# A change to a kernel

A Trainium2 kernel in raw Bass. Each change is traced through the code before it is run; then its result is given, and at the end why.

## The inputs

From the reference program:

~~~python
kernel_name = 'mk_conv_preact_d4_conv_nchw32_f53d75'
~~~

The reference program's inputs, by name, type and shape:

~~~text
x: float32 [8, 32, 256, 256]
L0_conv_w1: float32 [32, 32, 3, 3]
L0_conv_b1: float32 [32]
L0_conv_g1: float32 [32]
L0_conv_beta1: float32 [32]
L0_conv_w2: float32 [32, 32, 3, 3]
L0_conv_b2: float32 [32]
L0_conv_g2: float32 [32]
L0_conv_beta2: float32 [32]
L1_conv_t_grid: float32 [1, 256]
L1_conv_x_grid: float32 [1, 256]
L1_conv_wp1r: float32 [32, 32, 4]
L1_conv_wp1i: float32 [32, 32, 4]
L1_conv_wp2r: float32 [32, 32, 4]
L1_conv_wp2i: float32 [32, 32, 4]
L1_conv_wrr: float32 [32, 32, 4, 4]
L1_conv_wri: float32 [32, 32, 4, 4]
L2_conv_pn_g: float32 [32]
L2_conv_pn_b: float32 [32]
L2_conv_k1_ln_g: float32 [16]
L2_conv_k1_ln_b: float32 [16]
L2_conv_k1_ws: float32 [16, 128]
L2_conv_k1_wb: float32 [16, 16]
L2_conv_k1_bb: float32 [16]
L2_conv_k2_ln_g: float32 [16]
L2_conv_k2_ln_b: float32 [16]
L2_conv_k2_ws: float32 [16, 128]
L2_conv_k2_wb: float32 [16, 16]
L2_conv_k2_bb: float32 [16]
L2_conv_k3_ln_g: float32 [32]
L2_conv_k3_ln_b: float32 [32]
L2_conv_k3_ws: float32 [32, 256]
L2_conv_k3_wb: float32 [32, 32]
L2_conv_k3_bb: float32 [32]
L2_conv_k4_ln_g: float32 [32]
L2_conv_k4_ln_b: float32 [32]
L2_conv_k4_ws: float32 [32, 256]
L2_conv_k4_wb: float32 [32, 32]
L2_conv_k4_bb: float32 [32]
~~~

## The kernel

This version passes the check below. Parts that the changes do not touch are left out, as marked.

~~~python
from contextlib import ExitStack
import numpy as np
import concourse.bass as bass
from concourse import mybir
F32 = mybir.dt.float32
F32R = mybir.dt.float32r
I32 = mybir.dt.int32
ALU = mybir.AluOpType
ACT = mybir.ActivationFunctionType
P = 128
QUAD = 32
IMAGES, CH, ROWS, COLS = 8, 32, 256, 256
GROUP = P // CH
HALVES = IMAGES // GROUP
BAND = 8
BANDS = ROWS // BAND
TILE = BAND * COLS
BANK = 512
# ... lines 19 to 27 left out
def pipeline(eng, count, stages):
    deep = max(lag for lag, _ in stages)
    for t in range(deep + 1):
        for lag, step in stages:
            if t >= lag:
                step(t - lag)
    with eng.Fori(deep + 1, count) as t:
        for lag, step in stages:
            step(t - lag)
    for t in range(count, count + deep):
        for lag, step in stages:
            if t - lag < count:
                step(t - lag)
def pipeline_by_two(eng, count, stages):
    deep = max(lag for lag, _ in stages)
    first = deep + 2 - deep % 2
    def round_(number, parity):
        for lag, step in stages:
# ... lines 46 to 54 left out
def wait_past(eng, sem, value):
    if not isinstance(value, int) or value > 0:
        eng.wait_ge(sem, value)
def wait_both(eng, sem_a, value_a, sem_b, value_b):
    value_a, value_b = (v if isinstance(v, int) else eng.to_reg(v) for v in (value_a, value_b))
    wait_past(eng, sem_a, value_a)
    wait_past(eng, sem_b, value_b)
# ... lines 62 to 69 left out
        last = dve.scalar_tensor_tensor(y, t, 1.5, y, ALU.add, ALU.mult)
# ... lines 71 to 87 left out
    last = dve.scalar_tensor_tensor(y, q, RSQRT[0], y, ALU.add, ALU.mult)
# ... lines 89 to 94 left out
class Net:
# ... lines 96 to 98 left out
    def sb(self, ctx, name, shape, dt=F32):
        self.count += 1
        return ctx.enter_context(self.nc.sbuf_tensor(f"{name}_{self.count}", shape, dt))
    def ps(self, ctx, name, shape):
        self.count += 1
        return ctx.enter_context(self.nc.psum_tensor(f"{name}_{self.count}", shape, F32))
    def sem(self, ctx, name):
        self.count += 1
        if ctx not in self.sems:
            self.sems[ctx] = []
            ctx.callback(self.clear, ctx)
        self.sems[ctx].append(self.nc.alloc_semaphore(f"{name}_{self.count}"))
        return self.sems[ctx][-1]
# ... lines 112 to 114 left out
    def scratch(self, name):
        return self.nc.dram_tensor(name, [BANDS, HALVES, P, TILE], F32).ap()
def load_constants(net, ctx, names):
    nc, ins = net.nc, net.ins
    selections = [n for n in names if n.startswith("c_sel")]
    own = {n: net.sb(ctx, n, list(ins[n].shape), F32R if n in selections else F32) for n in names}
    net.c.update({n.removeprefix("c_"): tile for n, tile in own.items()})
    with ExitStack() as local:
        staged = {n: net.sb(local, "staged", list(ins[n].shape)) for n in selections}
        loaded = net.sem(local, "loaded")
# ... lines 125 to 135 left out
def norm_vectors(net, stats, average, eps, scale, bias, gamma=None, beta=None):
    nc = net.nc
    n = stats.shape[1]
    with ExitStack() as local:
# ... lines 140 to 146 left out
        loaded, own, gmean, sp_ready, gvar = (net.sem(local, k) for k in ("loaded", "own", "gmean", "spread", "gvar"))
# ... lines 148 to 189 left out
def input_stats(net, x_rows, stats):
    nc = net.nc
    span = 2
    with ExitStack() as local:
        xt = net.sb(local, "xt", [P, HALVES, span * TILE])
        part = net.sb(local, "part", [P, HALVES, span * TILE // BANK * 6])
        loaded = [net.sem(local, f"loaded{h}") for h in range(HALVES)]
# ... lines 197 to 201 left out
        def _(sp):
            def load(t):
                for h in range(HALVES):
                    wait_past(sp, used[h], t)
                    sp.dma_start(xt[:, h, :], wide[P * h:P * h + P, t, :]).then_inc(loaded[h], 16)
# ... lines 207 to 236 left out
def conv_layer(net, source, scale, bias, weights, conv_bias, target, stats, first):
# ... lines 238 to 241 left out
    with ExitStack() as local:
        def sb(name, shape, dt=F32):
            return net.sb(local, name, shape, dt)
# ... lines 245 to 254 left out
        part = sb("part", [P, HALVES, CHUNKS2 * 6])
# ... lines 256 to 261 left out
        def sem(name):
            return net.sem(local, name)
        uc_loaded, measured = ([sem(f"{k}{h}") for h in range(2)] for k in ("uc_loaded", "measured"))
        loaded, stored = ([[sem(f"{k}{parity}{h}") for h in range(2)] for parity in range(2)] for k in ("loaded", "stored"))
# ... lines 266 to 282 left out
        def _(sp):
# ... lines 284 to 286 left out
            def load(r, parity):
                for h in range(HALVES):
                    wait_both(sp, normed, 2 * (r - 2) + h + 1, squared, 2 * (r - 2) + h + 1)
                    if first:
                        rows = source[P * h:P * h + P, :].rearrange("p (r w) -> p r w", w=COLS)
                        bands = source[P * h:P * h + P, :].rearrange("p (t n) -> p t n", n=TILE)
                        main = bands[:, r, :]
                        above = rows[:, (r * BAND + ROWS - 1) % ROWS, :]
                        below = rows[:, (r * BAND + BAND) % ROWS, :]
                    else:
                        main = source[r, h]
                        above = source[(r + BANDS - 1) % BANDS, h, :, (BAND - 1) * COLS:]
                        below = source[(r + 1) % BANDS, h, :, 0:COLS]
                    sp.dma_start(xt[:, parity, h, 1:BAND + 1, :].rearrange("p r w -> p (r w)"), main).then_inc(loaded[parity][h], 16)
                    sp.dma_start(xt[:, parity, h, 0, :], above).then_inc(loaded[parity][h], 16)
                    sp.dma_start(xt[:, parity, h, BAND + 1, :], below).then_inc(loaded[parity][h], 16)
# ... lines 303 to 311 left out
            def store(r, parity, h):
                sp.wait_ge(taken_out, 2 * r + h + 1)
                sp.dma_start(target[r, h], v_sb[:, parity, h, :]).then_inc(stored[parity][h], 16)
# ... lines 315 to 389 left out
        def _(pe):
# ... lines 391 to 441 left out
            def convolve(r, h, groups):
                pe.wait_ge(uc_loaded[h], (r + 1) * 256)
                for k in groups:
                    p, o = k // 2, k % 2
                    wait_past(pe, evacuated, (2 * r + h) * 4 + k - 1)
                    for d in range(3):
                        for b in range(GROUP):
                            last = m.matmul(conv[QUAD * b:QUAD * b + QUAD, k % 2, :], w_sb[:, o, d, :],
                                            uc[:, h, b, 2 * p:2 * p + 2, d:d + COLS], start=(d == 0), stop=(d == 2),
                                            tile_position=(0, QUAD * b))
# ... lines 452 to 487 left out
        def _(dve):
# ... lines 489 to 547 left out
            def take_u(r, slot):
# ... lines 549 to 553 left out
                elif slot == 1:
# ... lines 555 to 558 left out
                    product_u(1, 2, 4, slice(0, 4), 1).then_inc(taken_u, 1)
                else:
                    product_u(1, 6, 4, slice(0, 4), 0).then_inc(taken_u, 1)
# ... lines 562 to 565 left out
            def measure(r, parity, h, chunks):
# ... lines 567 to 569 left out
                if chunks[-1] == CHUNKS2 - 1:
                    last.then_inc(measured[h], 1)
# ... lines 572 to 597 left out
def residual_layer(net, x_rows, source, scale, bias, target, stats):
    nc, c = net.nc, net.c
    CHUNKS = TILE // BANK
    with ExitStack() as local:
        def sb(name, shape, dt=F32):
            return net.sb(local, name, shape, dt)
# ... lines 604 to 607 left out
        part = sb("part", [P, HALVES, CHUNKS * 6])
# ... lines 609 to 611 left out
        def sem(name):
            return net.sem(local, name)
        x_loaded, stored = ([sem(f"{k}{h}") for h in range(2)] for k in ("x_loaded", "stored"))
        loaded = [[sem(f"loaded{parity}{h}") for h in range(2)] for parity in range(2)]
        rectified, squared, summed, read, norms, tanhs, factors, spread_ready, o_ready, added, half_ready, x1_ready, measured = (
            sem(k) for k in ("rectified", "squared", "summed", "read", "norms", "tanhs", "factors", "spread_ready",
                             "o_ready", "added", "half_ready", "x1_ready", "measured"))
        block = local.enter_context(nc.Block())
        def quad(n):
            return slice(QUAD * n, QUAD * n + QUAD)
# ... lines 622 to 624 left out
        def two_bands(eng, band, ahead=0):
# ... lines 626 to 635 left out
        def _(sp):
            def load(r, parity):
                for h in range(HALVES):
                    wait_past(sp, squared, 2 * (r - 2) + h + 1)
                    sp.dma_start(tt[:, parity, h, :], source[r, h]).then_inc(loaded[parity][h], 16)
# ... lines 641 to 645 left out
            def store(r, _):
                for h in range(HALVES):
                    wait_both(sp, x1_ready, 2 * r + h + 1, half_ready, 2 * r + h + 1)
                    sp.dma_start(target[r, h], x1[:, h, :]).then_inc(stored[h], 16)
            pipeline_by_two(sp, BANDS, [(0, load), (2, store), (1, load_x)])
            for h in range(HALVES):
                sp.wait_ge(stored[h], 16 * BANDS)
        @block.scalar
        def _(act):
            a = nc.scalar
            def squares(r, parity, h):
                act.wait_ge(loaded[parity][h], 8 * (r - parity) + 16)
                wait_past(act, o_ready, 2 * (r - 2) + h + 1)
                t, rectified_t = tt[:, parity, h, :], r_sb[:, parity, h, :]
                a.activation(rectified_t, t, ACT.Relu, bias=bias, scale=scale).then_inc(rectified, 1)
                wait_past(act, summed, 2 * (r - 1) + h + 1)
# ... lines 662 to 667 left out
            def evacuate(r, h):
                wait_past(act, stored[h], 16 * r)
                wait_past(act, measured, 2 * (r - 1) + h + 1)
# ... lines 671 to 684 left out
        def _(pe):
            mm = nc.tensor
            def sum_squares(r, h):
# ... lines 688 to 696 left out
                last.then_inc(summed, 1)
            def spread_factors(r, h):
                pe.wait_ge(factors, r + 1)
                wait_past(pe, o_ready, 2 * r + h)
# ... lines 701 to 705 left out
            def add(r, h):
                pe.wait_ge(x_loaded[h], 16 * r + 16)
                wait_past(pe, x1_ready, 2 * r + h)
                for n in range(2):
                    mm.matmul(total[:, n, :], c["ident"][:], xt[:, h, cols(2 + n)], start=True, stop=False)
                pe.wait_ge(o_ready, 2 * r + h + 1)
                for n in range(2):
                    last = mm.matmul(total[:, n, :], c["ident"][:], o_sb[:, h, cols(2 + n)], start=False, stop=True)
                last.then_inc(added, 1)
# ... lines 715 to 728 left out
        def _(dve):
            v = nc.vector
            def product(r, parity, h):
                wait_past(dve, added, 2 * (r - 1) + h + 1)
                dve.wait_ge(spread_ready, 2 * r + h + 1)
                v.tensor_tensor(o_sb[:, h, :], r_sb[:, parity, h, :], spread[:].rearrange("p n w -> p (n w)"), ALU.mult).then_inc(o_ready, 1)
            def add(r, h):
                dve.wait_ge(x_loaded[h], 16 * r + 16)
                wait_past(dve, stored[h], 16 * r)
                dve.wait_ge(o_ready, 2 * r + h + 1)
                v.tensor_tensor(x1[:, h, ON_DVE], o_sb[:, h, ON_DVE], xt[:, h, ON_DVE], ALU.add).then_inc(half_ready, 1)
            def norm(r):
                dve.wait_ge(summed, 2 * r + 2)
# ... lines 742 to 760 left out
            def measure(r, h):
# ... lines 762 to 766 left out
                last.then_inc(measured, 1)
# ... lines 768 to 782 left out
MODES = 4
KP = CH * MODES
SUB = ROWS // 2
def spread_table(net, vectors, table):
    nc = net.nc
    with ExitStack() as local:
        wide = net.sb(local, "wide", [P, HALVES, P])
        rows = net.ps(local, "rows", [P, HALVES, P])
        ready, done = net.sem(local, "wide_ready"), net.sem(local, "rows_ready")
# ... lines 792 to 803 left out
def pole_kernels(net, g1, g2):
    nc, ins = net.nc, net.ins
    N = CH * KP
    with ExitStack() as local:
# ... lines 808 to 813 left out
        consts, inverse, transformed, kept = (net.sem(local, k) for k in ("consts", "inverse", "transformed", "kept"))
        poles = [net.sem(local, f"poles{n}") for n in range(2)]
        block = local.enter_context(nc.Block())
        CHUNKS = N // BANK
        PER = BANK // KP
        @block.sync
        def _(sp):
            sp.dma_start(dft[:], ins["c_dft"]).then_inc(consts, 16)
            sp.dma_start(freq[:], ins["c_freq"]).then_inc(consts, 16)
            for n, name in enumerate(("x_grid", "t_grid")):
                sp.dma_start(grid[:, n, :], ins[name][:, 0:3].to_broadcast([P, 3])).then_inc(consts, 16)
# ... lines 825 to 828 left out
        def _(dve):
            v = nc.vector
            dve.wait_ge(consts, 64)
# ... lines 832 to 867 left out
        def _(act):
            a = nc.scalar
            for n in range(2):
                for k in range(CHUNKS):
                    act.wait_ge(transformed, n * CHUNKS + k + 1)
                    i = slice(PER * k, PER * k + PER)
                    real, imag = (acc[:, k % 2, z, :].rearrange("p (i m) -> p i m", m=KP) for z in range(2))
                    if n == 0:
                        a.copy(g1[:, i, 0, :], real)
                        a.copy(g1[:, i, 1, :], imag).then_inc(kept, 1)
                    else:
                        a.mul(g2[:, i, 0, :], imag, -1.0)
                        a.copy(g2[:, i, 1, :], real)
                        a.copy(g2[:, i, 2, :], imag).then_inc(kept, 1)
def residues(net, source, scale_table, bias_table, g1, g2, coef):
    nc, ins = net.nc, net.ins
    with ExitStack() as local:
        rows = net.sb(local, "rows", [P, 2, IMAGES, COLS])
        xs = net.sb(local, "xs", [P, IMAGES, SUB])
        t_sb = net.sb(local, "t_sb", [P, 2, IMAGES, 2, KP])
        res = net.sb(local, "res", [P, CH, 2, MODES])
        prod = net.sb(local, "prod", [P, 4, 2, 2, 2, KP])
        acc = net.sb(local, "acc", [P, 4, 2, 2, 2, KP])
        mask = net.sb(local, "mask", [P, KP])
        t_ps = net.ps(local, "t_ps", [P, 2, 2, 2, KP])
        o_ps = net.ps(local, "o_ps", [P, 4, 2, 2, KP])
        consts, t_ready, t_kept, o_ready, weighted, added, sampled = (net.sem(local, k) for k in (
            "consts", "t_ready", "t_kept", "o_ready", "weighted", "added", "sampled"))
        cleared = net.sem(local, "cleared")
        loaded = [net.sem(local, f"loaded{j}") for j in range(2)]
        block = local.enter_context(nc.Block())
        PAIRS = CH // 2
        @block.sync
        def _(sp):
            sp.dma_start(res[:], ins["res"]).then_inc(consts, 16)
            sp.dma_start(mask[:], ins["c_mask"]).then_inc(consts, 16)
            def load(t):
                for j in range(2):
                    wait_past(sp, sampled, (2 * (t - 1) + j + 1))
                    for b in range(IMAGES):
                        src = source[:, b // GROUP, CH * (b % GROUP) + 2 * t + j, :]
                        src = src.rearrange("r (y z w) -> r y z w", z=2, w=COLS)[:, :, 0, :]
                        sp.dma_start(rows[:, j, b, :], src).then_inc(loaded[j], 16)
            pipeline(sp, PAIRS, [(0, load)])
        @block.vector
        def _(dve):
            v = nc.vector
            def sample(t, j):
                dve.wait_ge(loaded[j], 128 * t + 128)
                wait_past(dve, t_ready, 4 * (2 * t + j))
                for b in range(IMAGES):
                    col = b * CH + 2 * t + j
# ... lines 920 to 922 left out
            def weight(t, j, pairs):
                i = 2 * t + j
                for b in pairs:
                    dve.wait_ge(o_ready, 4 * i + b + 1)
                    wait_past(dve, added, 4 * (i - 1) + b + 1)
                    for z in range(2):
                        last = v.tensor_tensor(prod[:, b, z].rearrange("p c z (k q) -> p (c z) k q", q=MODES),
                                               o_ps[:, b].rearrange("p c z (k q) -> p (c z) k q", q=MODES),
                                               res[:, i, z, :].unsqueeze(1).unsqueeze(1).to_broadcast([P, 4, CH, MODES]),
                                               ALU.mult)
                    last.then_inc(weighted, 1)
            dve.wait_ge(consts, 32)
            v.memset(acc[:], 0.0).then_inc(cleared, 1)
            pipeline(dve, PAIRS, [(2, lambda t: weight(t, 1, (0, 1))), (1, lambda t: sample(t, 1)), (2, lambda t: weight(t, 1, (2, 3))),
                                  (1, lambda t: weight(t, 0, (0, 1))), (0, lambda t: sample(t, 0)), (1, lambda t: weight(t, 0, (2, 3)))])
            dve.wait_ge(added, 4 * CH)
            for b in range(4):
                re, im = coef[:, 2 * b:2 * b + 2, 0, :], coef[:, 2 * b:2 * b + 2, 1, :]
# ... lines 941 to 943 left out
            flat = coef.rearrange("p a z n -> p (a z) n")
            v.tensor_tensor(flat, flat, mask[:].unsqueeze(1).to_broadcast([P, 2 * IMAGES, KP]), ALU.mult)
            v.drain()
        @block.gpsimd
        def _(pool):
            pool.wait_ge(cleared, 1)
            def add(t):
                for j in range(2):
                    i = 2 * t + j
                    for b in range(4):
                        pool.wait_ge(weighted, 4 * i + b + 1)
                        wait_past(pool, added, 4 * (i - 1) + b + 1)
                        dst = acc[:, b].rearrange("p z c y n -> p (z c y n)")
                        nc.gpsimd.tensor_tensor(dst, dst, prod[:, b].rearrange("p z c y n -> p (z c y n)"),
                                                ALU.add).then_inc(added, 1)
            pipeline(pool, PAIRS, [(0, add)])
        @block.scalar
        def _(act):
            def keep(t):
                for j in range(2):
                    i = 2 * t + j
                    for b in range(4):
                        act.wait_ge(t_ready, 4 * i + b + 1)
                        wait_past(act, o_ready, 4 * (i - 2) + b + 1)
                        nc.scalar.copy(t_sb[:, j, 2 * b:2 * b + 2], t_ps[:, b % 2]).then_inc(t_kept, 1)
            pipeline(act, PAIRS, [(0, keep)])
        @block.tensor
        def _(pe):
            m = nc.tensor
            def first(t, j):
                i = 2 * t + j
                pe.wait_ge(sampled, i + 1)
                for b in range(4):
                    wait_past(pe, t_kept, 4 * i + b - 1)
                    for k in range(2):
                        last = m.matmul(t_ps[:, b % 2, k].rearrange("p z n -> p (z n)"), xs[:, 2 * b + k, :],
                                        g1[:, i].rearrange("p z n -> p (z n)"), start=True, stop=True)
                    last.then_inc(t_ready, 1)
            def second(t, j):
                i = 2 * t + j
                for b in range(4):
                    pe.wait_ge(t_kept, 4 * i + b + 1)
                    wait_past(pe, weighted, 4 * (i - 1) + b + 1)
                    for k in range(2):
                        dst = o_ps[:, b, k].rearrange("p z n -> p (z n)")
                        m.matmul(dst, t_sb[:, j, 2 * b + k, 0, :], g2[:, i, 1:3].rearrange("p z n -> p (z n)"),
                                 start=True, stop=False)
                        last = m.matmul(dst, t_sb[:, j, 2 * b + k, 1, :], g2[:, i, 0:2].rearrange("p z n -> p (z n)"),
                                        start=False, stop=True)
                    last.then_inc(o_ready, 1)
            pipeline(pe, PAIRS, [(0, lambda t: first(t, 0)), (1, lambda t: second(t, 1)),
                                 (0, lambda t: first(t, 1)), (0, lambda t: second(t, 0))])
TWO_PI_1 = 6.28125
TWO_PI_2 = float(np.float32(np.round((2 * np.pi - TWO_PI_1) * 2 ** 21) / 2 ** 21))
TWO_PI_3 = float(2 * np.pi - TWO_PI_1 - TWO_PI_2)
ROUND = 1.5 * 2 ** 23
# ... lines 1000 to 1022 stand in the diff
        def _(sp):
# ... lines 1024 to 1077 stand in the diff
                v.drain()
                v.tensor_scalar(turns[:], ang[:], float(1 / (2 * np.pi)), ROUND, ALU.mult, ALU.add)
                v.drain()
                v.tensor_scalar(turns[:], turns[:], ROUND, None, ALU.subtract)
                for c in (TWO_PI_1, TWO_PI_2, TWO_PI_3):
                    v.drain()
                    v.scalar_tensor_tensor(ang[:], turns[:], -c, ang[:], ALU.mult, ALU.add)
                v.drain()
                v.tensor_scalar(ang[:], ang[:], PI_BELOW, -PI_BELOW, ALU.min, ALU.max)
# ... lines 1087 to 1150 stand in the diff
    GROUPS = CH // 2
    with ExitStack() as local:
        mean, var, d, e, g, y, t = (net.sb(local, k, [P, CH, IMAGES]) for k in ("mean", "var", "d", "e", "g", "y", "t"))
        ones = net.sb(local, "ones", [P, P])
        pick = net.sb(local, "pick", [P, P])
        pm = net.ps(local, "pm", [P, 2, BANK])
        s_mean, s_gm, s_e, s_gv = (net.sem(local, k) for k in ("mean", "gmean", "spread", "gvar"))
        block = local.enter_context(nc.Block())
        flat = lambda a: a[:].rearrange("p i a -> p (i a)")
        @block.tensor
        def _(pe):
            pe.wait_ge(s_mean, 1)
            nc.tensor.matmul(pm[:, 0, 0:N], ones[:], flat(mean), start=True, stop=True).then_inc(s_gm, 1)
            pe.wait_ge(s_e, 1)
            nc.tensor.matmul(pm[:, 1, 0:N], ones[:], flat(e), start=True, stop=True).then_inc(s_gv, 1)
        @block.vector
        def _(dve):
            v = nc.vector
            six = stats.rearrange("p i (a s) -> p i a s", s=6)
            def over_pairs(dst, src):
                s4 = src.rearrange("p (g two a) -> p g two a", two=2, a=IMAGES)
                d4 = dst[:].rearrange("p (g two) a -> p g two a", two=2)
                v.tensor_copy(flat(t), src)
                v.drain()
                t4 = t[:].rearrange("p (g two) a -> p g two a", two=2)
                for k in range(2):
                    v.tensor_tensor(d4[:, :, k, :], t4[:, :, 0, :], t4[:, :, 1, :], ALU.add)
                v.drain()
            v.memset(ones[:], 0.5 / P)
            v.tensor_tensor(mean[:], six[:, :, :, 1], six[:, :, :, 4], ALU.add)
            v.tensor_tensor(d[:], six[:, :, :, 1], six[:, :, :, 4], ALU.subtract)
            v.tensor_tensor(var[:], six[:, :, :, 2], six[:, :, :, 5], ALU.add)
            v.drain()
            v.tensor_scalar(mean[:], mean[:], 0.5, None, ALU.mult).then_inc(s_mean, 1)
# ... lines 1185 to 1188 left out
            v.scalar_tensor_tensor(var[:], var[:], 1.0 / BANK, d[:], ALU.mult, ALU.add)
# ... lines 1190 to 1203 left out
            for src, dst in ((y, scale), (g, bias)):
                for h in range(HALVES):
                    own = src[:, :, GROUP * h:GROUP * h + GROUP].rearrange("p i a -> p a i")
                    v.tensor_tensor(pick[:].rearrange("p (a i) -> p a i", a=GROUP), own,
                                    c["ident"][:].rearrange("p (a i) -> p a i", a=GROUP), ALU.mult)
                    v.drain()
                    v.reduce_sum(dst[:, h:h + 1], pick[:], axis=mybir.AxisListType.X)
                    v.drain()
BASES = 8
def kan_constants(net, ctx):
# ... lines 1214 to 1218 left out
    k["grown"] = net.sb(ctx, "grown", [P, HALVES, P])
# ... lines 1220 to 1223 left out
def prepare_kan(net, k, scale, bias):
    nc, ins = net.nc, net.ins
    with ExitStack() as local:
        shift = net.ps(local, "shift", [P, HALVES])
        scale_of, more_of = (net.sb(local, n, [P, GROUP, HALVES]) for n in ("scale_of_image", "one_more"))
        loaded, shifted = (net.sem(local, s) for s in ("loaded", "shifted"))
# ... lines 1230 to 1233 left out
        def _(sp):
            for n in names:
                sp.dma_start(k[n][:], ins[n]).then_inc(loaded, 16)
            for n in range(GROUP):
                for g in range(GROUP):
                    sp.dma_start(scale_of[QUAD * n:QUAD * n + QUAD, g, :], scale[QUAD * g:QUAD * g + QUAD, :]).then_inc(loaded, 16)
            sp.wait_ge(loaded, 16 * count)
        @block.tensor
        def _(pe):
            pe.wait_ge(loaded, 16 * count)
            nc.tensor.matmul(shift[:], k["c_center"][:, 0, :], bias, start=True, stop=True).then_inc(shifted, 1)
        @block.vector
        def _(dve):
            v = nc.vector
            vec = k["kan_vec"]
            dve.wait_ge(loaded, 16 * count)
            v.tensor_scalar(more_of[:], scale_of[:], 1.0, None, ALU.add)
            v.drain()
            for h in range(HALVES):
                for n in range(GROUP):
                    rows = slice(QUAD * n, QUAD * n + QUAD)
                    for g in range(GROUP):
                        own = slice(QUAD * g, QUAD * g + QUAD)
                        v.tensor_scalar(k["pn_center"][rows, h, own], k["c_center"][rows, 0, rows], scale_of[rows, g, h:h + 1], None, ALU.mult)
                        v.tensor_scalar(k["grown"][rows, h, own], net.c["ident"][rows, rows], more_of[rows, g, h:h + 1], None, ALU.mult)
# ... lines 1259 to 1275 left out
NORMS = (PN,) + KANS
MOVED_BY_ACT = (PN,)
LARGEST = 3.0e38
UNITS = 128
# ... lines 1280 to 1323 left out
        last, at = self.items[self.index[kind, self.middle] - 1]
        return last, t + (at - self.middle)
def window_layer(net, k, source, bias, target, stats):
    nc, c = net.nc, net.c
    TILES = BANDS * HALVES
    CHUNKS = TILE // BANK
    PAIRS = BASES // 2
# ... lines 1331 to 1337 left out
    with ExitStack() as local:
        def sb(name, shape, dt=F32):
            return net.sb(local, name, shape, dt)
        X, R, Z, W, D = (sb(n, [P, TILE]) for n in ("x", "x_to_x3", "z", "silu_z", "back_k2"))
        Y, U = sb("y", [P, 2, TILE]), sb("silu_y", [P, 2, TILE])
        kin, ku = sb("kin", [P, 2, TILE]), sb("ku", [P, 2, TILE])
        turned, B = sb("columns_first", [P, TILE]), sb("back_k1", [P, TILE])
# ... lines 1345 to 1348 left out
        part = sb("part", [P, CHUNKS * 6])
        norm, out = (net.ps(local, n, [P, CHUNKS, BANK]) for n in ("norm", "out"))
        norm_flat, out_flat = (a[:].rearrange("p n c -> p (n c)") for a in (norm, out))
        def sem(name):
            return net.sem(local, name)
        def sem_of(name, kinds):
            return {kind: net.sem(local, f"{name}{kind}") for kind in kinds}
        centered, moved, squared, var_ready, var_taken, factors, spread_ready, scaled = (sem_of(n, NORMS) for n in (
            "centered", "moved", "squared", "var_ready", "var_taken", "factors", "spread_ready", "scaled"))
        (normed, args, exps, ratios, grown, used, copied_y, copied_u, summed, measured, x_loaded, r_loaded, stored) = (
            sem(n) for n in ("normed", "args", "exps", "ratios", "grown", "used", "copied_y", "copied_u", "summed",
# ... lines 1360 to 1378 left out
        def after(t, first=1):
# ... lines 1380 to 1384 left out
        class Round:
            def __init__(self, number, parity):
                self.number, self.parity = number, parity
            def due(self, unit, position):
                if (unit - position) % UNITS:
                    return None, 0
                ahead = (unit - position) // UNITS
# ... lines 1392 to 1404 left out
        def _(sp):
# ... lines 1406 to 1413 left out
            def load_r(t, h):
                pieces = chunks_first(source[band(t, h), h])
                wait_both(sp, stored, 16 * t, measured, t)
                for n in range(CHUNKS):
                    sp.dma_start(R[rows(n), :].rearrange("c (g w) -> c g w", g=GROUP), pieces[n]).then_inc(r_loaded, 16)
            def store(t, h):
                tile_ = target[band(t, h), h]
                sp.wait_ge(evacuated[K4], t + 1)
                sp.dma_start(tile_, R[:]).then_inc(stored, 16)
# ... lines 1423 to 1434 left out
            def give_back(kind, t):
                if kind == K1:
                    wait_both(sp, used, BASES * slot_no(K3, t - 1) + (SILU_AT + 1) if after(t) else 0, evacuated[kind], t + 1)
                else:
                    wait_both(sp, summed, t, evacuated[kind], t + 1)
                for i in range(G):
                    sp.dma_start(back[kind][P // G * i:P // G * i + P // G].rearrange("p (z n) -> p z n", z=BAND),
                                 ku[:, kind - K1, COLS * i:COLS * i + COLS]).then_inc(back_loaded[kind], 16)
# ... lines 1443 to 1459 left out
            sp.wait_ge(stored, 16 * TILES)
        @block.scalar
        def _(act):
            a = nc.scalar
            def move(kind, t, h):
                act.wait_ge(centered[kind], t + 1)
                if kind == PN:
                    a.activation(X[:], norm_flat, ACT.Identity, bias=k["pn_shift"][:, h:h + 1]).then_inc(moved[kind], 1)
                else:
                    a.activation(norm_in(kind, h), norm_flat, ACT.Identity).then_inc(moved[kind], 1)
            def square(kind, t, h):
# ... lines 1471 to 1473 left out
                act.wait_ge(moved[kind], t + 1)
                a.activation(sq[:], norm_in(kind, h), ACT.Square).then_inc(squared[kind], 1)
            def tanh(kind, t, h):
# ... lines 1477 to 1483 left out
                else:
                    if after(t):
                        act.wait_ge(used, BASES * slot_no(K4, t - 1) + (SILU_AT + 1))
                    act.wait_ge(summed, t + 1)
                    a.activation(W[:], Z[:], ACT.Tanh, scale=0.5).then_inc(tanh_ready[kind], 1)
            def anchor(kind, j, t, h):
# ... lines 1490 to 1492 left out
                if after(b):
                    act.wait_ge(used, BASES * b + (2 * j + 1 - BASES))
                    act.wait_ge(grown, PAIRS * b + (j + 1 - PAIRS))
                a.activation(ex[:, j], norm_out(kind, h), ACT.Square, bias=k["offset"][:, kind - 1, 2 * j:2 * j + 1]).then_inc(args, 1)
            def exp(kind, j, t, h):
                act.wait_ge(args, PAIRS * slot_no(kind, t) + (j + 1))
                a.activation(ex[:, j], ex[:, j], ACT.Exp, scale=-1.0).then_inc(exps, 1)
            def growth(kind, t, h):
                act.wait_ge(scaled[kind], t + 1)
                wait_past(act, grown, PAIRS * slot_no(kind, t))
                a.activation(ratio[:], norm_out(kind, h), ACT.Exp, bias=k["ratio_b"][:, kind - 1:kind], scale=2.0).then_inc(ratios, 1)
            def evacuate(kind, t, h):
                act.wait_ge(used, BASES * slot_no(kind, t) + BASES)
                dst = R[:] if kind == K4 else silu_of(kind, h)
                a.activation(dst, out_flat, ACT.Identity, bias=out_b(kind, h)).then_inc(evacuated[kind], 1)
# ... lines 1508 to 1538 left out
        def _(dve):
# ... lines 1540 to 1544 left out
            def turn_y(t, h):
                dve.wait_ge(normed, t + 1)
                wait_past(dve, ku_loaded[K2], 128 * t)
                v.tensor_copy(columns_first(turned[:]), rows_first(Y[:, h])).then_inc(copied_y, 1)
            def turn_u(t, h):
                dve.wait_ge(u_ready[PN], t + 1)
                dve.wait_ge(kin_loaded[K2], 128 * t + 128)
                v.tensor_copy(columns_first(turned[:]), rows_first(U[:, h])).then_inc(copied_u, 1)
            def move(kind, t, h):
# ... lines 1554 to 1559 left out
                v.tensor_copy(norm_in(kind, h), norm_flat).then_inc(moved[kind], 1)
# ... lines 1561 to 1583 left out
            def total(t, h):
# ... lines 1585 to 1588 left out
                v.scalar_tensor_tensor(rows_first(Z[:]), rows_first(out_flat), out_b(K3, h), columns_first(D[:]), ALU.add,
                                       ALU.add).then_inc(summed, 1)
# ... lines 1591 to 1598 left out
            def grow(kind, j, t, h):
# ... lines 1600 to 1638 left out
        def _(pe):
# ... lines 1640 to 1678 left out
            def variance(kind, t, h):
                norm_banks_free("variance", kind, t)
                pe.wait_ge(squared[kind], t + 1)
                for i in range(GROUP):
                    for quarter in range(CHUNKS):
                        block_ = P * (GROUP * quarter + i)
                        last = m.matmul(norm[rows(quarter), 0, 0:P], k["c_kan_ones"][:, 0 if kind in (K1, K2) else 1, i, :],
                                        sq[:, block_:block_ + P], start=(i == 0), stop=(i == GROUP - 1),
                                        tile_position=(0, QUAD * quarter))
# ... lines 1688 to 1751 left out
def pattern_layer(net, source, scale, bias, out):
    nc, c = net.nc, net.c
    WEIGHT = 0.5 / 255
    DIRS = list(PATTERN)
    TERMS = [(direction, opposite) for direction in DIRS for opposite in (False, True)]
    CHUNKS = TILE // BANK
    with ExitStack() as local:
# ... lines 1759 to 1767 left out
        loaded = [[net.sem(local, f"loaded{parity}{h}") for h in range(HALVES)] for parity in range(2)]
        stored = [net.sem(local, f"stored{h}") for h in range(HALVES)]
        block = local.enter_context(nc.Block())
        bands = out.rearrange("b c r w -> (b c) (r w)").rearrange("p (t n) -> p t n", n=TILE)
        def quad(g):
            return slice(QUAD * g, QUAD * g + QUAD)
# ... lines 1774 to 1778 left out
        def _(sp):
            def load(r, parity):
                for h in range(HALVES):
                    pieces = ((slice(1, BAND + 1), source[r, h]), (slice(0, 1), source[(r + BANDS - 1) % BANDS, h, :, TILE - COLS:]),
                              (slice(HALO - 1, HALO), source[(r + 1) % BANDS, h, :, 0:COLS]))
                    wait_both(sp, x_taken, 2 * (r - 2) + h + 1, diff_ready, len(DIRS) * (2 * (r - 2) + h + 1))
                    for rows, src in pieces:
                        sp.dma_start(xt[:, parity, h, rows, 1:COLS + 1], src.rearrange("p (r w) -> p r w", w=COLS)).then_inc(
                            loaded[parity][h], 16)
            def store(r, _):
                for h in range(HALVES):
                    pieces = [bands[P * h:P * h + P, r, BANK * k:BANK * k + BANK].rearrange("(g c) w -> c g w", g=GROUP) for k in range(CHUNKS)]
                    sp.wait_ge(out_ready, 2 * r + h + 1)
                    for k in range(CHUNKS):
                        sp.dma_start(pieces[k], ot[quad(k), h, :].rearrange("c (g w) -> c g w", g=GROUP)).then_inc(stored[h], 16)
# ... lines 1794 to 1798 left out
        def _(dve):
# ... lines 1800 to 1806 left out
            for g in range(GROUP):
                own = c["ident"][quad(g), quad(g)]
# ... lines 1809 to 1819 left out
            def differences(r, parity, h):
# ... lines 1821 to 1827 left out
                for n, (dr, dc) in enumerate(DIRS):
                    rows, columns = region(dr, dc)
# ... lines 1830 to 1842 left out
        def _(act):
            a = nc.scalar
            act.wait_ge(prepared, 1)
            def tanh(r, h, n):
                act.wait_ge(diff_ready, len(DIRS) * (2 * r + h) + n + 1)
                rows, columns = region(*DIRS[n])
# ... lines 1849 to 1907 left out
def build_program(nc, ins, out):
    with ExitStack() as ctx:
        net = Net(nc, ctx, ins)
# ... lines 1911 to 1913 left out
        SW = BANDS * TILE // BANK * 6
        stats = net.sb(ctx, "stats", [P, HALVES, SW])
# ... lines 1916 to 1929 left out
        with ExitStack() as local:
            coef = net.sb(local, "coef", [P, IMAGES, 2, KP])
# ... lines 1932 to 1948 left out
def shape_constants():
# ... lines 1950 to 1963 left out
    turn = 2 * np.pi * ((p[:, None] * p[None]) % SUB) / SUB
# ... lines 1965 to 2021 left out
def kernel(**inputs):
# ... lines 2023 to 2026 left out
    ins = {n: nc.dram_tensor("in_" + n, v.shape, mybir.dt.from_np(v.dtype), kind="ExternalInput").ap()
# ... lines 2028 to 2032 left out
~~~

## The check

Each version is built for the chip and then run in the instruction-level simulator with its race detector on. The run must end, and the outputs must be finite and agree with the reference within bounds. A version can fail by a data race, a semaphore race, a deadlock, NaN or inf, wrong values, a read of memory that it has not written, or a refusal by the build. The simulator fills memory that was never written with NaN and refuses most reads of bytes that still belong to an earlier tile.

## Change 1, to the kernel above

~~~diff
--- before.py
+++ after.py
@@ -1000,23 +1000,42 @@
 PI_BELOW = 3.1415925
 def evaluate_residues(net, source, coef, target, stats):
     nc, ins = net.nc, net.ins
+    DEEP = 4
+    SETS = IMAGES // GROUP
+    BLOCK = KP // GROUP
     with ExitStack() as local:
         w = net.sb(local, "w", [P, 2, 2, CH])
         z = net.sb(local, "z", [P, 2, COLS])
         grow, ang, turns, sine, cosine = (net.sb(local, k, [P, 2, COLS]) for k in ("grow", "ang", "turns", "sin", "cos"))
-        e1, e2 = net.sb(local, "e1", [P, 2, 3, COLS]), net.sb(local, "e2", [P, 2, 2, COLS])
-        tmp = net.sb(local, "tmp", [P, 2, 2, COLS])
+        e1, e2 = net.sb(local, "e1", [P, 2, 2, COLS]), net.sb(local, "e2", [P, DEEP, 2, COLS])
+        e1_all = net.sb(local, "e1_all", [P, 2, GROUP, BANK])
+        by_image = net.sb(local, "by_image", [P, 3, SETS, GROUP, BLOCK])
+        tmp = net.sb(local, "tmp", [P, SETS, GROUP, 2, COLS])
         xin, xout = net.sb(local, "xin", [P, 2, IMAGES, BANK]), net.sb(local, "xout", [P, 2, IMAGES, BANK])
         part = net.sb(local, "part", [P, IMAGES * 6])
         half_pi = net.sb(local, "half_pi", [P, 1])
-        t_ps, o_ps = net.ps(local, "t_ps", [P, 2, BANK]), net.ps(local, "o_ps", [P, 2, BANK])
-        consts, angles, sines, grown, waves, t_ready, t_kept, o_ready, summed, measured = (net.sem(local, k) for k in (
-            "consts", "angles", "sines", "grown", "waves", "t_ready", "t_kept", "o_ready", "summed", "measured"))
+        t_ps, o_ps = net.ps(local, "t_ps", [P, GROUP, BANK]), net.ps(local, "o_ps", [P, GROUP, BANK])
+        consts, angles, sines, grown, waves, t_ready, t_kept, o_ready, summed, turned = (net.sem(local, k) for k in (
+            "consts", "angles", "sines", "grown", "waves", "t_ready", "t_kept", "o_ready", "summed", "turned"))
+        signed = net.sem(local, "signed")
         loaded = [net.sem(local, f"loaded{j}") for j in range(2)]
         stored = [net.sem(local, f"stored{j}") for j in range(2)]
+        copied = [net.sem(local, f"copied{j}") for j in range(2)]
         block = local.enter_context(nc.Block())
-        PAIRS = CH // 2
-        PREPARED, COMBINED = 1, 6
+        ROUNDS = CH // DEEP
+        COPIES = 16 * GROUP
+        def quad(g):
+            return slice(QUAD * g, QUAD * g + QUAD)
+        def staged(*steps):
+            stages = []
+            for j in range(DEEP):
+                for ahead, step in steps:
+                    own = (j + ahead - 2) % DEEP
+                    lag = (1 if j + ahead < 2 else 0)
+                    stages.append((lag, lambda t, own=own, step=step: step(t, own)))
+            return stages
+        def turn(t, j):
+            return 2 * t + j // 2
         def rows_of(tensor, a, i):
             return tensor[:, a // GROUP, CH * (a % GROUP) + i, :].rearrange("r (z n) -> r z n", n=2 * COLS)
         @block.sync
@@ -1024,54 +1043,64 @@
             sp.dma_start(w[:], ins["poles"]).then_inc(consts, 16)
             sp.dma_start(z[:, 0, :], ins["x_grid"].to_broadcast([P, COLS])).then_inc(consts, 16)
             sp.dma_start(z[:, 1, :], ins["t_grid"].to_broadcast([P, COLS])).then_inc(consts, 16)
+            for r in range(GROUP):
+                for g in range(GROUP):
+                    for part_ in range(2):
+                        sp.dma_start(by_image[quad(r), part_, :, g, :],
+                                     coef[quad(g), r::GROUP, part_, quad(g)]).then_inc(turned, 16)
             def load(t, j):
-                wait_past(sp, summed, IMAGES * (2 * (t - 1) + j + 1))
+                wait_past(sp, summed, IMAGES * (DEEP * t + j - 1))
                 for a in range(IMAGES):
-                    sp.dma_start(xin[:, j, a, :], rows_of(source, a, 2 * t + j)).then_inc(loaded[j], 16)
-            def store(t, j):
-                for a in range(IMAGES):
-                    sp.wait_ge(summed, IMAGES * (2 * t + j) + a + 1)
-                    sp.dma_start(rows_of(target, a, 2 * t + j), xout[:, j, a, :]).then_inc(stored[j], 16)
-            pipeline(sp, PAIRS, [(1, lambda t: store(t, 0)), (0, lambda t: load(t, 0)),
-                                 (1, lambda t: store(t, 1)), (0, lambda t: load(t, 1))])
+                    sp.dma_start(xin[:, j % 2, a, :], rows_of(source, a, DEEP * t + j)).then_inc(loaded[j % 2], 16)
+            def copy(t, j):
+                i = DEEP * t + j
+                wait_both(sp, waves, i + 1, t_ready, SETS * (i - 1))
+                for r in range(GROUP):
+                    sp.dma_start(e1_all[quad(r), j % 2], e1[:, j % 2].rearrange("(g p) z n -> p g (z n)", g=GROUP)).then_inc(
+                        copied[j % 2], 16)
+            def store(images):
+                def step(t, j):
+                    for a in images:
+                        sp.wait_ge(summed, IMAGES * (DEEP * t + j) + a + 1)
+                        sp.dma_start(rows_of(target, a, DEEP * t + j), xout[:, j % 2, a, :]).then_inc(stored[j % 2], 16)
+                return step
+            pipeline(sp, ROUNDS, staged((0, store(range(0, 5))), (2, copy), (0, store(range(5, IMAGES))), (2, load)))
             for j in range(2):
-                sp.wait_ge(stored[j], 16 * IMAGES * PAIRS)
+                sp.wait_ge(stored[j], 16 * IMAGES * CH // 2)
         @block.scalar
         def _(act):
             s = nc.scalar
             act.wait_ge(consts, 48)
             def growth(t, j):
-                i = 2 * t + j
+                i = DEEP * t + j
                 wait_past(act, waves, i)
                 for n in range(2):
                     last = s.activation(grow[:, n, :], z[:, n, :], ACT.Exp, scale=w[:, n, 0, bass.ds(i, 1)])
                 last.then_inc(grown, 1)
             def waves_of(t, j):
-                i = 2 * t + j
-                act.wait_ge(angles, i + 1)
+                act.wait_ge(angles, DEEP * t + j + 1)
                 s.activation(sine[:], ang[:], ACT.Sin)
                 s.activation(cosine[:], turns[:], ACT.Sin, bias=half_pi[:, 0:1], scale=-1.0).then_inc(sines, 1)
-            def keep(t, j, images):
-                for a in images:
-                    n = IMAGES * (2 * t + j) + a
+            def keep(group):
+                def step(t, j):
+                    n = SETS * (DEEP * t + j) + group
                     act.wait_ge(t_ready, n + 1)
-                    wait_past(act, o_ready, n - 1)
-                    s.copy(tmp[:, a % 2].rearrange("p z n -> p (z n)"), t_ps[:, a % 2, :]).then_inc(t_kept, 1)
-            stages = []
-            for j in range(2):
-                lag, other = 1 - j, 1 - j
-                stages += [(1, lambda t, j=j: keep(t, j, range(0, 2))), (lag, lambda t, j=other: growth(t, j)),
-                           (1, lambda t, j=j: keep(t, j, range(2, 5))), (lag, lambda t, j=other: waves_of(t, j)),
-                           (1, lambda t, j=j: keep(t, j, range(5, IMAGES)))]
-            pipeline(act, PAIRS, stages)
+                    wait_past(act, o_ready, GROUP * (n - 1))
+                    for h in range(2):
+                        s.copy(tmp[:, group, 2 * h:2 * h + 2].rearrange("p a z n -> p (a z n)"),
+                               t_ps[:, 2 * h:2 * h + 2].rearrange("p a n -> p (a n)")).then_inc(t_kept, 1)
+                return step
+            pipeline(act, ROUNDS, staged((0, keep(1)), (2, growth), (2, waves_of), (1, keep(0))))
         @block.vector
         def _(dve):
             v = nc.vector
             v.memset(half_pi[:], 0.5 * np.pi)
             v.drain()
+            dve.wait_ge(turned, 16 * 2 * GROUP * GROUP)
+            v.tensor_scalar(by_image[:, 2], by_image[:, 1], -1.0, None, ALU.mult).then_inc(signed, 1)
             dve.wait_ge(consts, 48)
             def prepare(t, j):
-                i = 2 * t + j
+                i = DEEP * t + j
                 wait_past(dve, sines, i)
                 for n in range(2):
                     v.tensor_scalar(ang[:, n, :], z[:, n, :], w[:, n, 1, bass.ds(i, 1)], None, ALU.mult)
@@ -1087,64 +1116,73 @@
                 v.drain()
                 v.scalar_tensor_tensor(turns[:], ang[:], -1.0, ang[:], ALU.mult, ALU.max).then_inc(angles, 1)
             def combine(t, j):
-                i = 2 * t + j
+                i = DEEP * t + j
                 dve.wait_ge(sines, i + 1)
                 dve.wait_ge(grown, i + 1)
-                wait_past(dve, o_ready, IMAGES * (i - 1))
-                v.tensor_tensor(e1[:, j, 1, :], grow[:, 0, :], cosine[:, 0, :], ALU.mult)
-                v.tensor_tensor(e1[:, j, 2, :], grow[:, 0, :], sine[:, 0, :], ALU.mult)
-                v.scalar_tensor_tensor(e1[:, j, 0, :], grow[:, 0, :], -1.0, sine[:, 0, :], ALU.mult, ALU.mult)
+                wait_past(dve, copied[j % 2], COPIES * turn(t, j))
+                wait_past(dve, o_ready, IMAGES * (i - 3))
+                v.tensor_tensor(e1[:, j % 2, 0, :], grow[:, 0, :], cosine[:, 0, :], ALU.mult)
+                v.tensor_tensor(e1[:, j % 2, 1, :], grow[:, 0, :], sine[:, 0, :], ALU.mult)
                 v.tensor_tensor(e2[:, j, 0, :], grow[:, 1, :], cosine[:, 1, :], ALU.mult)
                 v.scalar_tensor_tensor(e2[:, j, 1, :], grow[:, 1, :], -1.0, sine[:, 1, :], ALU.mult, ALU.mult).then_inc(waves, 1)
-            def add(t, j, images):
-                if images[0] == 0:
-                    dve.wait_ge(loaded[j], 16 * IMAGES * (t + 1))
-                    wait_past(dve, stored[j], 16 * IMAGES * t)
-                for a in images:
-                    dve.wait_ge(o_ready, IMAGES * (2 * t + j) + a + 1)
-                    v.scalar_tensor_tensor(xout[:, j, a, :], o_ps[:, a % 2, :], 1.0 / (SUB * SUB), xin[:, j, a, :],
-                                           ALU.mult, ALU.add).then_inc(summed, 1)
-                    v.drain()
-                    v.bn_stats(part[:, 6 * a:6 * a + 6], xout[:, j, a, :])
-                if images[-1] == IMAGES - 1:
-                    v.drain()
-                    v.tensor_copy(stats[:, 2 * t + j, :], part[:])
-                    v.drain()
-            stages = []
-            for j in range(2):
-                lag, other = 1 - j, 1 - j
-                stages += [(1, lambda t, j=j: add(t, j, range(0, PREPARED))), (lag, lambda t, j=other: prepare(t, j)),
-                           (1, lambda t, j=j: add(t, j, range(PREPARED, COMBINED))), (lag, lambda t, j=other: combine(t, j)),
-                           (1, lambda t, j=j: add(t, j, range(COMBINED, IMAGES)))]
-            pipeline(dve, PAIRS, stages)
+            def add(images):
+                def step(t, j):
+                    if images[0] == 0:
+                        dve.wait_ge(loaded[j % 2], 16 * IMAGES * (turn(t, j) + 1))
+                        wait_past(dve, stored[j % 2], 16 * IMAGES * turn(t, j))
+                    for a in images:
+                        dve.wait_ge(o_ready, IMAGES * (DEEP * t + j) + a + 1)
+                        v.scalar_tensor_tensor(xout[:, j % 2, a, :], o_ps[:, a % GROUP, :], 1.0 / (SUB * SUB), xin[:, j % 2, a, :],
+                                               ALU.mult, ALU.add).then_inc(summed, 1)
+                        v.drain()
+                        v.bn_stats(part[:, 6 * a:6 * a + 6], xout[:, j % 2, a, :])
+                    if images[-1] == IMAGES - 1:
+                        v.drain()
+                        v.tensor_copy(stats[:, DEEP * t + j, :], part[:])
+                        v.drain()
+                return step
+            pipeline(dve, ROUNDS, staged((0, add(range(0, 1))), (2, prepare), (0, add(range(1, 5))), (2, combine),
+                                         (0, add(range(5, IMAGES)))))
         @block.tensor
         def _(pe):
             m = nc.tensor
-            def contract(t, j):
-                i = 2 * t + j
-                pe.wait_ge(waves, i + 1)
-                def modes(a):
-                    n = IMAGES * i + a
-                    wait_past(pe, t_kept, n - 1)
-                    m.matmul(t_ps[:, a % 2, :], coef[:, a, 0, :], e1[:, j, 1:3].rearrange("p z n -> p (z n)"),
-                             start=True, stop=False)
-                    m.matmul(t_ps[:, a % 2, :], coef[:, a, 1, :], e1[:, j, 0:2].rearrange("p z n -> p (z n)"),
-                             start=False, stop=True).then_inc(t_ready, 1)
-                def image(a):
-                    n = IMAGES * i + a
-                    pe.wait_ge(t_kept, n + 1)
-                    wait_past(pe, summed, n - 1)
-                    for s in range(2):
-                        dst = o_ps[:, a % 2, COLS * s:COLS * s + COLS]
-                        m.matmul(dst, tmp[:, a % 2, 0, s::2], e2[:, j, 0, :], start=True, stop=False)
-                        last = m.matmul(dst, tmp[:, a % 2, 1, s::2], e2[:, j, 1, :], start=False, stop=True)
-                    last.then_inc(o_ready, 1)
-                modes(0)
-                for a in range(IMAGES):
-                    if a + 1 < IMAGES:
-                        modes(a + 1)
-                    image(a)
-            pipeline(pe, PAIRS, [(1, lambda t: contract(t, 0)), (1, lambda t: contract(t, 1))])
+            pe.wait_ge(signed, 1)
+            kept_due = pe.alloc_register("kept_due")
+            pe.reg_mov(kept_due, 2)
+            def modes(group):
+                def step(t, j):
+                    n = SETS * (DEEP * t + j) + group
+                    if group == 0:
+                        pe.wait_ge(copied[j % 2], COPIES * (turn(t, j) + 1))
+                    if not isinstance(n, int) or n > 0:
+                        pe.wait_ge(t_kept, kept_due)
+                        pe.reg_add(kept_due, kept_due, 2)
+                    for part_, columns, first, moved in ((0, slice(0, BANK), True, slice(0, BANK)),
+                                                         (2, slice(0, COLS), False, slice(COLS, BANK)),
+                                                         (1, slice(COLS, BANK), False, slice(0, COLS))):
+                        for r in range(GROUP):
+                            for g in range(GROUP):
+                                last = m.matmul(t_ps[quad(g), r, columns], by_image[quad(r), part_, group, g, :],
+                                                e1_all[quad(r), j % 2, g, moved], start=first, stop=not first,
+                                                tile_position=(QUAD * r, QUAD * g))
+                    last.then_inc(t_ready, 1)
+                return step
+            def image(images):
+                def step(t, j):
+                    i = DEEP * t + j
+                    for a in images:
+                        n, group = IMAGES * i + a, a // GROUP
+                        pe.wait_ge(t_kept, 2 * (SETS * i + group) + a % GROUP // 2 + 1)
+                        wait_past(pe, summed, n - 3)
+                        for s in range(2):
+                            dst = o_ps[:, a % GROUP, COLS * s:COLS * s + COLS]
+                            m.matmul(dst, tmp[:, group, a % GROUP, 0, s::2], e2[:, j, 0, :], start=True, stop=False)
+                            last = m.matmul(dst, tmp[:, group, a % GROUP, 1, s::2], e2[:, j, 1, :], start=False, stop=True)
+                        last.then_inc(o_ready, 1)
+                return step
+            pipeline(pe, ROUNDS, staged((0, image(range(0, 2))), (0, modes(1)), (0, image(range(2, 6))), (1, modes(0)),
+                                        (0, image(range(6, IMAGES)))))
+            pe.wait_ge(t_kept, kept_due)
 def norm_vectors_by_image(net, stats, scale, bias):
     nc, c = net.nc, net.c
     N = CH * IMAGES
~~~

### Trace

**Step 1. The hunks in order.**
- Constants: DEEP=4, SETS=2, BLOCK=32, ROUNDS=8, COPIES=64.
- Buffers: `e1` becomes [P,2,2,256] and `e2` [P,4,2,256]. `e1_all` [P,2,4,512] and `by_image` [P,3,2,4,32] are new, and `tmp` is [P,2,4,2,256].
- PSUM: `t_ps` and `o_ps` take four banks each.
- Semaphores: `measured` goes. `turned`, `signed` and `copied[2]` arrive.
- `staged` and `turn` set the order of steps and the parity count.
- SP: 32 DMAs from `coef` to `by_image`, a new `copy` step, and reworked `load` and `store`.
- ACT: `keep(group)` makes two copies of two banks each.
- DVE: `by_image[:, 2]` is negated, and `combine` and `add` are reindexed.
- PE: `modes` uses 32x32 tiles, with the register `kept_due`. `image` works over four banks.

**Step 2. Does the schedule cover every channel once?** At slot s=4t+j, a step with `ahead` handles channel s+ahead-2.
- For ahead=0, j=0,1 give own 2,3 with lag 1, and j=2,3 give 0,1 with lag 0.
- For ahead=1, j=0 gives own 3 with lag 1. For ahead=2, own=j with lag 0.
- `pipeline(…, 8, …)` runs t=0,1, loops 2..7, then runs t=8 for lag 1 only. That finishes channels 30 and 31. Each channel occurs once, in rising order.

**Step 3. The algebra.** Formerly the first half was c0·cos - c1·sin and the second c0·sin + c1·cos.
- The new triple gives c0·[cos,sin] over 512 columns, then part 2 (-c1) times sin into 0:256, then part 1 times cos into 256:512. The results are equal.
- `coef[quad(g), r::GROUP, part_, quad(g)]` is [32,2,32] and gives images r and r+4. It matches `by_image[quad(r), part_, :, g, :]`.
- Only diagonal 32-blocks are used. `coef` was multiplied by `mask`, whose contents are left out. The (k q) layout with q=4 fits a diagonal in k, and eight such blocks fit one quad.

**Step 4. PSUM use in `modes`.** The output is `t_ps[quad(g), r, columns]` at tile (32r,32g).
- Row tile r writes only bank r, so no two row tiles share a bank. Column tiles in a bank hold different quadrants.
- The Trainium skill's PSUM page says `first_mm` clears one bank over the quadrants written. Each tile's start therefore touches only its own bank and quadrant, and both later halves fall on set bits.
- One increment on the last matmul is enough, because the TensorE page says matmuls complete in program order.
- Eight banks are used in all. `window_layer` also allocates eight locally, so nothing permanent stands in the way.

**Step 5. `kept_due`.** Modes run as n=0 (slot 1), n=1 and 2 (slot 2), and so on.
- n=0 skips the wait, n=1 waits for 2, and n=2 waits for 4, so n waits for 2n. `keep` adds two per n, so every `t_ps` bank is free.
- Sixty-three waits leave the register at 128. The closing wait for 128 equals 64·2.

**Step 6. `image` and `keep`.**
- For i=5, a=6, n=46: t_kept >= 2·11+1+1=24, the second copy of group 11. summed >= 43 is image 42, the last user of bank 2.
- `keep` at n=11 waits for o_ready >= 40, the end of group 9, which last read `tmp[:, 1]`.
- At n=0 and 1 the wait falls away.

**Step 7. `e1`, `e1_all` and `e2`.**
- `combine(6)` waits for copied[0] >= 64·3, so copies of channels 0, 2 and 4 have landed. It also waits for o_ready >= 24, so channel 2 has left `e2[:, 2]`.
- `copy(6)` waits for waves >= 7 and t_ready >= 10, so both modes of channel 4 have left `e1_all[:, 0]`.
- `modes(0)` of channel 6 waits for copied[0] >= 256, all four copies.
- Was dropping PE's wait on `waves` safe for `e2`? Waves, then SP, then the DMAs, then copied, then PE forms a chain that orders the `e2` writes.
- Could copy(i+2) fill the count early? It needs waves >= i+3, and `combine(i+2)` first waits for the full count of copy(i). It cannot.

**Step 8. `xin` and `xout`.** `load(i)` waits for summed >= 8(i-1), the end of channel i-2. `add` waits for loaded >= 128(turn+1) and stored >= 128·turn. The final stored total is 16·8·16=2048, equal to `16 * IMAGES * CH // 2`.

**Step 9. First reads.** `turned` totals 32·16=512, equal to the wait. The negate follows it, and PE waits for `signed`. `half_pi` and `consts` keep their old order. The `sine`/`cosine` overwrite is held by `growth`'s wait for waves >= i.

**Step 10. Deadlock at slot s.**
- PE image 0-1(s-2) needs keep(0)(s-2), made in ACT slot s-1. modes(1)(s-2) needs that keep too.
- keep(1)(s-2) comes first in ACT slot s and feeds image 4,5. Image 5 needs the first two adds, which surround `prepare(s)`. That needs sines(s-1), already made.
- modes(0)(s-1) needs copy(s-1), issued in SP slot s-1.
- combine(s) needs waves_of(s), which ACT reaches before keep(0)(s-1).
- SP's copy(s) needs stores 0-4, whose adds precede combine(s). Adds 5-7 need no later copy. No cycle appears.

**Step 11. The source of `copy`.** `e1[:, j % 2].rearrange("(g p) z n -> p g (z n)", g=GROUP)` has shape [32,4,512], and its second dimension steps 32 partitions, 32·1024 elements.
- The Trainium skill's DMA page says such an SBUF-side pattern builds and runs, but on the chip takes partitions from dim 0 only. That would send g=1..3 elsewhere in the row.
- Read flat, the addresses are exactly the (g,p) rows that `modes` expects. The Trainium skill does not say which reading the simulator takes. No printed line closes this point.

**Step 12. Space.** Local SBUF goes from about 93 KB to about 127 KB. With `coef` 8 KB and `stats` 6 KB, that fits if `g1` and `g2` are released first. Those lines are left out.

**Step 13. Weighing.** Every wait, count and tile position checks out, and every flag checks out by the PSUM page. The riskiest new access is the partition-splitting read of `e1` in `copy`. Its ordering is closed by `wait_both(sp, waves, i + 1, …)`, but its addressing rests on the simulator's reading of the pattern. A faithful chip model would fail there with an access out of bounds or unwritten. With the rest consistent down to the closing `kept_due` wait, a pass is expected, with real doubt kept on that line.

Verdict before the run: it passes the check (chance of passing: 66 in 100).

### Result

The version was refused by the build.

~~~text
AssertionError: Cannot rearrange SBTensorHandle or PSumTensorHandle across different partitions
  line 1067, in _: pipeline(sp, ROUNDS, staged((0, store(range(0, 5))), (2, copy), (0, store(range(5, IMAGES))), (2, load)))
  line 33, in pipeline: step(t - lag)
  line 1035, in <lambda>: stages.append((lag, lambda t, own=own, step=step: step(t, own)))
  line 1059, in copy: sp.dma_start(e1_all[quad(r), j % 2], e1[:, j % 2].rearrange("(g p) z n -> p g (z n)", g=GROUP)).then_inc(
~~~

## Why change 1 failed

Another version passed the same check. Against the failing version:

~~~diff
--- before.py
+++ after.py
@@ -1020,6 +1020,8 @@
         signed = net.sem(local, "signed")
         loaded = [net.sem(local, f"loaded{j}") for j in range(2)]
         stored = [net.sem(local, f"stored{j}") for j in range(2)]
+        put_done = [net.sem(local, f"put_done{j}") for j in range(2)]
+        bounced = nc.dram_tensor("e1_bounced", [2, P, BANK], F32).ap()
         copied = [net.sem(local, f"copied{j}") for j in range(2)]
         block = local.enter_context(nc.Block())
         ROUNDS = CH // DEEP
@@ -1052,11 +1054,13 @@
                 wait_past(sp, summed, IMAGES * (DEEP * t + j - 1))
                 for a in range(IMAGES):
                     sp.dma_start(xin[:, j % 2, a, :], rows_of(source, a, DEEP * t + j)).then_inc(loaded[j % 2], 16)
+            def put(t, j):
+                sp.wait_ge(waves, DEEP * t + j + 1)
+                sp.dma_start(bounced[j % 2], e1[:, j % 2].rearrange("p z n -> p (z n)")).then_inc(put_done[j % 2], 16)
             def copy(t, j):
-                i = DEEP * t + j
-                wait_both(sp, waves, i + 1, t_ready, SETS * (i - 1))
+                wait_both(sp, put_done[j % 2], 16 * (turn(t, j) + 1), t_ready, SETS * (DEEP * t + j - 1))
                 for r in range(GROUP):
-                    sp.dma_start(e1_all[quad(r), j % 2], e1[:, j % 2].rearrange("(g p) z n -> p g (z n)", g=GROUP)).then_inc(
+                    sp.dma_start(e1_all[quad(r), j % 2], bounced[j % 2].rearrange("(g p) n -> p g n", g=GROUP)).then_inc(
                         copied[j % 2], 16)
             def store(images):
                 def step(t, j):
@@ -1064,7 +1068,7 @@
                         sp.wait_ge(summed, IMAGES * (DEEP * t + j) + a + 1)
                         sp.dma_start(rows_of(target, a, DEEP * t + j), xout[:, j % 2, a, :]).then_inc(stored[j % 2], 16)
                 return step
-            pipeline(sp, ROUNDS, staged((0, store(range(0, 5))), (2, copy), (0, store(range(5, IMAGES))), (2, load)))
+            pipeline(sp, ROUNDS, staged((0, store(range(0, 5))), (2, put), (0, store(range(5, IMAGES))), (2, copy), (2, load)))
             for j in range(2):
                 sp.wait_ge(stored[j], 16 * IMAGES * CH // 2)
         @block.scalar
@@ -1163,7 +1167,7 @@
                         for r in range(GROUP):
                             for g in range(GROUP):
                                 last = m.matmul(t_ps[quad(g), r, columns], by_image[quad(r), part_, group, g, :],
-                                                e1_all[quad(r), j % 2, g, moved], start=first, stop=not first,
+                                                e1_all[quad(r), j % 2, g, moved], start=first, stop=(part_ == 1),
                                                 tile_position=(QUAD * r, QUAD * g))
                     last.then_inc(t_ready, 1)
                 return step
~~~

The assertion comes from the source operand in `copy`: `e1[:, j % 2].rearrange("(g p) z n -> p g (z n)", g=GROUP)`. `e1` is an SBUF tensor, and its 128 partitions are dim 0. The pattern splits them into g=4 and p=32, then moves g behind p, giving [32, 4, 512] with a later step of 32 partitions. The rule is in the message: an SBUF or PSUM handle may not be rearranged across partitions. The traceback enters through `pipeline` and `staged` on the first `copy`, channel 0, while the SP block is being recorded, so no wait or count matters.

The repair's `put` writes `e1` with `rearrange("p z n -> p (z n)")`, which leaves partitions alone, into DRAM `bounced`. `copy` then splits "(g p)" on the DRAM side. The wait `put_done[j % 2], 16 * (turn(t, j) + 1)` orders that read after the write has landed. Reuse of `bounced` is ordered too: `put` of channel i+2 waits for its `waves`, and `combine` of i+2 first waits for the full `copied` count of channel i. The illegal view is gone, so this is a cure. The repair also changes `stop=not first` to `stop=(part_ == 1)` in `modes`. That line plays no part in this message, and no run shown tells whether the old flag would have passed.

The Trainium skill's DMA page says such SBUF patterns build and run but mis-address. The message disagrees: here the builder rejects the view earlier.

On a chip. The build refuses this version, so no program exists and nothing reaches a chip.

The trace in hindsight. Step 11 found the right expression and its 32·1024-element step, cited the DMA page's warning, then left the outcome to how the simulator would read the pattern. It assumed the line would build and never asked whether the builder's `rearrange` accepts it; step 13 likewise offered only a pass or a bad access at run time.

The printed code gave strong hints. In `store` of `pattern_layer`, "(g c) w -> c g w" is applied to DRAM, while the SBUF side is cut into `ot[quad(k), h, :]`. The change's own `by_image` DMAs go quad by quad too. The printed SBUF rearranges, such as "p r w -> p (r w)", keep p whole. Together with the page's "Do the blocking with separate DMAs or on the DRAM side", this made `copy` the odd line out and a fault the likelier forecast. A known-bad operand was given 66 per cent for passing.

The counts recomputed in steps 2 and 5 to 8 hold. The trace's claims about order, flags and values were never run for this version. Step 13's statement that every flag checks out is therefore untested, and the passing version does change the `stop` flag in `modes`.

To carry over. When a change adds a DMA that spreads or gathers partitions, check that no SBUF or PSUM operand splits or moves its partition dim in `rearrange`. The blocking belongs in separate partition slices or on the DRAM side, with a completion wait if the data is bounced through DRAM.
